# A change to a kernel

A Trainium2 kernel in raw Bass. Each change is traced through the code before it is run; then its result is given, and at the end why.

## The inputs

From the reference program:

~~~python
kernel_name = 'mk_early_fusion_d2_tok_img768_r4_703fcb'
~~~

The reference program's inputs, by name, type and shape:

~~~text
x: float32 [16, 3, 96, 96]
txt: float32 [16, 32, 192]
L0_tok_W: float32 [192, 768]
L0_attn_norm_scale: float32 [192]
L0_attn_norm_bias: float32 [192]
L0_attn_W_attn: float32 [192, 576]
L0_attn_b_attn: float32 [576]
L0_attn_W_proj: float32 [192, 192]
L0_attn_b_proj: float32 [192]
L0_attn_sinks: float32 [12]
L0_attn_rezero: float32 [1]
L0_ffn_Wr: float32 [16, 192]
L0_ffn_W1: float32 [16, 192, 768]
L0_ffn_b1: float32 [16, 768]
L0_ffn_W2: float32 [16, 768, 192]
L0_ffn_b2: float32 [16, 192]
L1_attn_qkv_weight: float32 [576, 192]
L1_attn_qkv_bias: float32 [576]
L1_attn_proj_weight: float32 [192, 192]
L1_attn_proj_bias: float32 [192]
L1_ffn_enc_w: float32 [192, 64]
L1_ffn_enc_b: float32 [64]
L1_ffn_sw_w: float32 [64, 8]
L1_ffn_sw_b: float32 [8]
L1_ffn_w1: float32 [8, 192, 64]
L1_ffn_b1: float32 [8, 64]
L1_ffn_w2: float32 [8, 64, 192]
L1_ffn_b2: float32 [8, 192]
~~~

## The kernel

This version passes the check below. Parts that the changes do not touch are left out, as marked.

~~~python
from contextlib import ExitStack
import concourse.bass as bass
from concourse import mybir
ALU = mybir.AluOpType
ACT = mybir.ActivationFunctionType
F32 = mybir.dt.float32
BF16 = mybir.dt.bfloat16
AX_X = mybir.AxisListType.X
P = 128
B = 16
NPATCH = 36
NTXT = 32
T = NPATCH + NTXT
C = 192
C1 = C - P
HEADS = 12
HD = C // HEADS
SLOT = 32
NG = HEADS // 4
HALF = 6 * T
PF = 6
PAIR = 64 + NPATCH
E0, F0 = 16, 768
E1, R1 = 8, 64
FC = F0 // P
TOK = B * T
TOPK = 2
S = P
NBLK = (TOPK * TOK + E0 * (S - 1)) // S
NPICK = TOPK * B
MAXB = -(-TOK // S)
ROUND = 12582912.0
U32 = mybir.dt.uint32
I32 = mybir.dt.int32
RC = E1 * R1 // P
G4 = 4 * T
EPS = 1e-5
MASKED = -1.0e30
def fusion_kernel(nc, t, out):
    with ExitStack() as ctx:
        def sb(name, shape, dt=F32):
            return ctx.enter_context(nc.sbuf_tensor(name, shape, dt))
        def sem(name):
            return ctx.enter_context(nc.semaphore(name))
        bank = [ctx.enter_context(nc.psum_tensor(f"bank{i}", [P, 512], F32)) for i in range(4)]
        quad = ctx.enter_context(nc.psum_tensor("quad", [P, 4, 512], F32))
# ... lines 47 to 49 left out
        mask16 = sb("mask16", [T, HALF], BF16)
        mask_in = sb("mask_in", [T, T])
        sel = sb("sel", [E1, RC * P])
        rope_in = sb("rope_in", [T, 2, HD])
        rope_c, rope_s = rope_in[:, 0, :], rope_in[:, 1, :]
        patches = sb("patches", [P, B // 2, PF, PAIR])
        w_tok = sb("w_tok", [P, PF, C])
        qkv_w0 = [sb(f"qkv_w0_{l}", [P, 3 * C]) for l in range(2)]
        qkv_w1 = [sb(f"qkv_w1_{l}", [C1 + 1, 3 * C]) for l in range(2)]
        proj_w = [sb(f"proj_w{l}", [P, 2, C]) for l in range(2)]
        proj_b = [sb(f"proj_b{l}", [T, C]) for l in range(2)]
        ln0, ln1 = sb("ln0", [P, 2]), sb("ln1", [C1, 2])
        sinks = sb("sinks", [T, HEADS])
        sinks4 = sb("sinks4", [T, HEADS])
        rezero = sb("rezero", [T, 1])
        router0, router1 = sb("router0", [P, E0]), sb("router1", [C1, E0])
        enc_w0, enc_w1 = sb("enc_w0", [P, R1]), sb("enc_w1", [C1 + 1, R1])
        sw_w = sb("sw_w", [R1 + 1, E1])
        f1_w0, f1_w1 = sb("f1_w0", [P, E1 * R1]), sb("f1_w1", [C1 + 1, E1 * R1])
        f1_w2 = sb("f1_w2", [P, RC, C])
        f1_b2 = sb("f1_b2", [E1, C])
        h = sb("h", [T, B, C])
        stats = sb("stats", [T, B, 6])
        lnv = sb("lnv", [T, 8, B])
        mean, rstd = sb("mean", [T, B]), sb("rstd", [T, B])
        xn = sb("xn", [T, C])
        xT0, xT1 = sb("xT0", [P, T]), sb("xT1", [C1 + 1, T])
        v_all = sb("v_all", [T, B, HEADS, HD])
        v_cur = sb("v_cur", [T, HEADS // 2, 4, HD])
        rope_a, rope_b = sb("rope_a", [T, 2 * HEADS, HD]), sb("rope_b", [T, 2 * HEADS, HD])
        qk = sb("qk", [T, 2 * HEADS, SLOT])
        qT = sb("qT", [P, NG, T])
        kT = sb("kT", [P, NG, 4, T])
        top = sb("top", [T, B, HEADS])
        sink_e = sb("sink_e", [T, B, HEADS])
        sc = sb("sc", [T, HEADS, T])
        pT = sb("pT", [T, HEADS, T])
        prob = sb("prob", [T, HEADS, T])
        den, rden = sb("den", [T, HEADS]), sb("rden", [T, HEADS])
        oT = sb("oT", [P, 2, T])
        XT0, XT1 = sb("XT0", [P, B * T]), sb("XT1", [C1 + 1, B * T])
        encT = sb("encT", [R1 + 1, B * T])
        lg = sb("lg", [T, B, E0])
        r1, r2, r3 = (sb(f"route{i}", [T, B, E0]) for i in range(3))
        one_hot1 = sb("one_hot1", [T, B, E1])
        oneT, oneT16 = sb("oneT", [E1, B * T]), sb("oneT16", [E1, B * T], BF16)
        sel16 = sb("sel16", [E1, RC * P], BF16)
        yT0, yT1 = sb("yT0", [P, G4]), sb("yT1", [C1, G4])
        rs = [sb(f"rs{i}", [T, B]) for i in range(4)]
        iota = sb("iota", [P, P])
        tri_in = sb("tri_in", [T, T])
        tri16, ones16 = sb("tri16", [T, T], BF16), sb("ones16", [T, T], BF16)
        tick, warm = sb("tick", [1, 1]), sb("warm", [1, 1])
        tok1, pad = sb("tok1", [T, 1]), sb("pad", [P, NBLK])
        pick = [sb(f"pick{k}", [T, B, E0]) for k in range(TOPK)]
        gates = sb("gates", [T, TOPK, B])
        picks16 = sb("picks16", [T, B, E0], BF16)
        picked = sb("picked", [T, E0])
        limits = sb("limits", [T, MAXB])
        over = sb("over", [T, E0, MAXB])
        nblk, blk_a, blk_b, first_slot = (sb(x, [T, E0]) for x in ("nblk", "blk_a", "blk_b", "first_slot"))
        place = sb("place", [T, B, E0])
        slot, blk_of, in_blk = (sb(x, [T, TOPK, B]) for x in ("slot", "blk_of", "in_blk"))
        in_hot = sb("in_hot", [T, NPICK, S], BF16)
        blk_hot = sb("blk_hot", [T, NPICK, NBLK], BF16)
        named = sb("named", [T, NPICK, 2, NBLK], BF16)
        passed = sb("passed", [1, NBLK, E0])
        expert_f = sb("expert_f", [1, NBLK])
        expert_i = sb("expert_i", [1, NBLK], I32)
        who = sb("who", [P, 2, NBLK])
        wt = [sb(f"wt{i}", [P, NBLK]) for i in range(4)]
        row_in, row_out = sb("row_in", [P, NBLK], U32), sb("row_out", [P, NBLK], U32)
        idx_in = [sb(f"idx_in{i}", [P, 1], U32) for i in range(2)]
        idx_out = [sb(f"idx_out{i}", [P, 1], U32) for i in range(2)]
        xg = [sb(f"xg{i}", [P, C]) for i in range(2)]
        xs0 = [sb(f"xs0_{i}", [P, S]) for i in range(2)]
        xs1 = [sb(f"xs1_{i}", [C1 + 1, S]) for i in range(2)]
        w1a = [sb(f"w1a{i}", [P, F0]) for i in range(2)]
        w1b = [sb(f"w1b{i}", [C1 + 1, F0]) for i in range(2)]
        w2a = [sb(f"w2a{i}", [P, FC, C]) for i in range(2)]
        b2a = [sb(f"b2a{i}", [P, C]) for i in range(2)]
        hb = [sb(f"hb{i}", [P, FC, S]) for i in range(2)]
        ys = [sb(f"ys{i}", [P, C]) for i in range(2)]
        xn_all = sb("xn_all", [T, B, C])
        yout = v_all[:, :, :, :].rearrange("t b h d -> t b (h d)")
        yk = [yout, xn_all]
        pixels = patches[:, :, :, :].rearrange("p i c n -> p (i c n)")
        hid, gm = (pixels[:, i * RC * G4:(i + 1) * RC * G4].rearrange("p (c n) -> p c n", c=RC) for i in range(2))
        marks = pixels[:, 2 * RC * G4:4 * RC * G4].bitcast(BF16).rearrange("p (c n) -> p c n", c=RC)
        patch_in = [sem(f"patch_in{i}") for i in range(B // 4)]
        tok_in, txt_in, attn_in, late_in = (sem(x) for x in ("tok_in", "txt_in", "attn_in", "late_in"))
        ln_stored, out_sent = (sem(x) for x in ("ln_stored", "out_sent"))
        picks_in = [sem(f"picks_in{i}") for i in range(B // 4)]
        w1_in = [sem(f"w1_in{i}") for i in range(2)]
        w2_in = [sem(f"w2_in{i}") for i in range(2)]
        x_in = [sem(f"x_in{i}") for i in range(2)]
        y_out = [sem(f"y_out{i}") for i in range(2)]
        (pick_done, count_ps, sort_step, who_ready, rb_set, who_ps, rows_ready, idx_set, xg_ps, xs_sb, hid_ps, hid_sb,
         blk_ps, ys_done, moe_done) = (sem(x) for x in (
             "pick_done", "count_ps", "sort_step", "who_ready", "rb_set", "who_ps", "rows_ready", "idx_set", "xg_ps",
             "xs_sb", "hid_ps", "hid_sb", "blk_ps", "ys_done", "moe_done"))
        (filled, patch_ps, patch_sb, stats_done, sqrt_done, ln_step, ln_done, xn_done, xT_ps, xT_sb, v_ps, qk_ps, v_sb,
         rope_mul, qk_done, qkT_ps, q_sb, k_sb, s_ps, top_raw, top_done, s_sub, e_done, sink_done, pT_ps, pT_sb, o_ps,
         den_done, rden_done, p_done, v_set, b_added, oT_sb, y_ps, h_done) = (sem(x) for x in (
             "filled", "patch_ps", "patch_sb", "stats_done", "sqrt_done", "ln_step", "ln_done", "xn_done", "xT_ps",
             "xT_sb", "v_ps", "qk_ps", "v_sb", "rope_mul", "qk_done", "qkT_ps", "q_sb", "k_sb", "s_ps", "top_raw",
             "top_done", "s_sub", "e_done", "sink_done", "pT_ps", "pT_sb", "o_ps", "den_done", "rden_done", "p_done",
             "v_set", "b_added", "oT_sb", "y_ps", "h_done"))
        (f_xT_ps, f_xT_sb, f_hadd, f_enc_ps, f_enc_sb, f_log_ps, f_route, f_exp, oneT_ps, oneT_sb, mark_ps,
         f_hid_ps, f_hid_sb, gm_done, yT_ps, yT_sb, f_y_ps, yout_done) = (sem(x) for x in (
             "f_xT_ps", "f_xT_sb", "f_hadd", "f_enc_ps", "f_enc_sb", "f_log_ps", "f_route", "f_exp", "oneT_ps",
             "oneT_sb", "mark_ps", "f_hid_ps", "f_hid_sb", "gm_done", "yT_ps", "yT_sb", "f_y_ps",
             "yout_done"))
        one16_done, sel_done = sem("one16_done"), sem("sel_done")
        named_done, slot_known = sem("named_done"), sem("slot_known")
        mark_sb = [sem(f"mark_sb{i}") for i in range(2)]
        ln_rows = nc.dram_tensor("ln_rows", (TOK, C), F32, kind="Internal").ap()
        y_rows = nc.dram_tensor("y_rows", (TOPK * TOK + NBLK * S, C), F32, kind="Internal").ap()
        attn_consts = [
            (ident[:, :], t["ident"]),
            (qkv_w0[0][:, :], t["qkv0"][0:P]), (qkv_w1[0][:, :], t["qkv0"][P:C + 1]),
            (ln0[:, :], t["ln0"][0:P]), (ln1[:, :], t["ln0"][P:C]),
            (rope_in[:, :, :], t["rope"]), (mask_in[:, :], t["mask"]), (tri_in[:, :], t["tri"]),
            (proj_w[0][:, 0, :], t["proj0"][0:P]), (proj_w[0][0:C1, 1, :], t["proj0"][P:C]), (proj_b[0][:, :], t["bproj0"].to_broadcast([T, C])),
            (sinks[:, :], t["sinks"].to_broadcast([T, HEADS])), (rezero[:, :], t["rezero"].to_broadcast([T, 1])),
        ]
        late_consts = [
            (router0[:, :], t["wrT"][0:P]), (router1[:, :], t["wrT"][P:C]),
            (iota[:, :], t["iota"].to_broadcast([P, P])),
            (tok1[:, :], t["tok1"]), (pad[:, :], t["pad"]),
            (qkv_w0[1][:, :], t["qkv1"][0:P]), (qkv_w1[1][:, :], t["qkv1"][P:C + 1]),
            (proj_w[1][:, 0, :], t["proj1"][0:P]), (proj_w[1][0:C1, 1, :], t["proj1"][P:C]), (proj_b[1][:, :], t["bproj1"].to_broadcast([T, C])),
            (enc_w0[:, :], t["encw"][0:P]), (enc_w1[:, :], t["encw"][P:C + 1]), (sw_w[:, :], t["sww"]),
            (f1_w0[:, :], t["f1w1"][0:P]), (f1_w1[:, :], t["f1w1"][P:C + 1]),
            (f1_w2[:, :, :], t["f1w2"].rearrange("(c p) n -> p c n", p=P)), (f1_b2[:, :], t["f1b2"]),
            (sel[:, :], t["sel"]),
        ]
        ATTN_IN, LATE_IN = 16 * len(attn_consts), 16 * len(late_consts)
        FILLS = 9
        def blk(m, k):
            return 2 * m + k, k % 2, m + k // 2 + 1
        def positive(x):
            return not isinstance(x, int) or x > 0
        HB, LB = B // 2, B - 4
        TURN_BANKS = [(1, 3), (4, 5)]
        def static_in(s, table):
            return isinstance(s, int) and s in table
        def keep_mark(engine, copy, i):
            engine.wait_ge(mark_ps, i + 1)
            g, c = i // RC, i % RC
            copy(marks[:, c, g * G4:(g + 1) * G4], bank[4 + i % 4][:, 0:G4]).then_inc(mark_sb[i % 2], 1)
        DEPTH = 5
        def in_flight(s, lag):
            return not isinstance(s, int) or lag <= s < B + lag
        block = ctx.enter_context(nc.Block())
        @block.sync
        def _(sp):
            sp.dma_start(w_tok[:, :, :], t["wtokT"]).then_inc(tok_in, 16)
            sp.dma_start(h[NPATCH:T, :, :], t["txt"].rearrange("b n c -> n b c")).then_inc(txt_in, 16)
            for i in range(B // 4):
                sp.dma_start(patches[:, 2 * i:2 * i + 2, :, :], t["patchT"][i]).then_inc(patch_in[i], 16)
            for dst, src in attn_consts:
                sp.dma_start(dst, src).then_inc(attn_in, 16)
            for dst, src in late_consts:
                sp.dma_start(dst, src).then_inc(late_in, 16)
            sp.wait_ge(xn_done, 2 * B)
            sp.dma_start(ln_rows.rearrange("(b t) c -> t b c", b=B), xn_all[:, :, :]).then_inc(ln_stored, 16)
            def expert_of(j):
                e = sp.value_load(expert_i[0:1, bass.ds(j, 1)], min_val=0, max_val=E0 - 1)
                return bass.ds(e, 1)
            def load_first(m, k):
                j, p, u = blk(m, k)
                e = expert_of(j)
                if positive(j - 1):
                    sp.wait_ge(hid_ps, 2 * (j - 1))
                w1 = t["w1"][e, :, :].rearrange("o k f -> (o k) f")
                sp.dma_start(w1a[p][:, :], w1[0:P]).then_inc(w1_in[p], 16)
                sp.dma_start(w1b[p][:, :], w1[P:C + 1]).then_inc(w1_in[p], 16)
            def load_second(m, k):
                j, p, u = blk(m, k)
                e = expert_of(j)
                if positive(j - 1):
                    sp.wait_ge(blk_ps, j - 1)
                    sp.wait_ge(ys_done, j - 1)
                w2 = t["w2"][e, :, :].rearrange("o p n -> (o p) n")
                sp.dma_start(w2a[p][:, :, :].rearrange("p c n -> p (c n)"), w2).then_inc(w2_in[p], 16)
                sp.dma_start(b2a[p][:, :], t["b2"][e, :].to_broadcast([P, C])).then_inc(w2_in[p], 16)
            sp.wait_ge(who_ready, 1)
            load_first(0, 0)
            load_second(0, 0)
            load_first(0, 1)
            load_second(0, 1)
            load_first(0, 2)
            load_first(0, 3)
            load_second(0, 2)
            with sp.Fori(1, NBLK // 2 - 1) as m:
                for k in range(2):
                    load_first(m, k + 2)
                    load_second(m, k + 1)
            load_second(NBLK // 2 - 1, 1)
            for p in range(2):
                sp.wait_ge(y_out[p], 16 * (NBLK // 2))
            sp.wait_ge(f_hadd, B)
            for g in range(B // 4):
                for k in range(TOPK):
                    rows = y_rows[k * TOK + g * G4:k * TOK + (g + 1) * G4].rearrange("(b t) c -> t b c", b=4)
                    sp.dma_start(yk[k][:, 4 * g:4 * g + 4, :], rows).then_inc(picks_in[g], 16)
            for g in range(B // 4):
                sp.wait_ge(yout_done, 4 * g + 4)
                sp.dma_start(out.rearrange("b n c -> n b c")[:, 4 * g:4 * g + 4, :],
                             yout[:, 4 * g:4 * g + 4, :]).then_inc(out_sent, 16)
            sp.wait_ge(out_sent, 16 * (B // 4))
        @block.gpsimd
        def _(pool):
            nc.gpsimd.memset(qk[:, :, :], 0.0).then_inc(filled, 1)
            nc.gpsimd.memset(kT[:, :, :, :], 0.0).then_inc(filled, 1)
            nc.gpsimd.memset(v_cur[:, :, :, :], 0.0).then_inc(filled, 1)
            nc.gpsimd.memset(xT1[:, :], 1.0).then_inc(filled, 1)
            nc.gpsimd.memset(XT1[:, :], 1.0).then_inc(filled, 1)
            nc.gpsimd.memset(encT[:, :], 1.0).then_inc(filled, 1)
            for p in range(2):
                nc.gpsimd.memset(xs1[p][:, :], 1.0).then_inc(filled, 1)
            nc.gpsimd.memset(ones16[:, :], 1.0).then_inc(filled, 1)
            pool.wait_ge(filled, FILLS)
            pool.wait_ge(attn_in, ATTN_IN)
            def attention(l):
                base = l * B
                def set_v(b):
                    pool.wait_ge(v_sb, base + b + 1)
                    if positive(base + b):
                        pool.wait_ge(o_ps, base + b)
                    nc.gpsimd.tensor_copy(v_cur[:, :, ::3, :],
                                          v_all[:, b, :, :].rearrange("p (a two) d -> p a two d", two=2)).then_inc(v_set, 1)
                def add_bias(b):
                    pool.wait_ge(xn_done, 2 * base + b + 1)
                    nc.gpsimd.tensor_tensor(h[:, b, :], h[:, b, :], proj_b[l][:, :], ALU.add).then_inc(b_added, 1)
                def rope_add(b):
                    pool.wait_ge(rope_mul, b + 1)
                    if positive(b):
                        pool.wait_ge(qkT_ps, b)
                    nc.gpsimd.tensor_tensor(qk[:, :, 0:HD], rope_a[:, :, :], rope_b[:, :, :],
                                            ALU.add).then_inc(qk_done, 1)
                def divide(b):
                    pool.wait_ge(rden_done, base + b + 1)
                    if positive(base + b):
                        pool.wait_ge(pT_ps, base + b)
                    nc.gpsimd.tensor_tensor(prob[:, :, :], sc[:, :, :],
                                            rden[:, :].unsqueeze(2).to_broadcast([T, HEADS, T]),
                                            ALU.mult).then_inc(p_done, 1)
                def step(s):
                    if in_flight(s, 3):
                        set_v(s - 3)
                    if in_flight(s, 0):
                        add_bias(s)
                    if l == 0 and in_flight(s, 0):
                        rope_add(s)
                    if in_flight(s, 2):
                        divide(s - 2)
                for s in range(DEPTH + 1):
                    step(s)
                with pool.Fori(DEPTH + 1, B - 1, 2) as s:
                    step(s)
                    step(s + 1)
                for s in range(B, B + DEPTH):
                    step(s)
            pool.wait_ge(rb_set, 1)
            attention(0)
            def add_ln(b):
                pool.wait_ge(xn_done, B + b + 1)
                nc.gpsimd.tensor_tensor(h[:, b, :], h[:, b, :], xn_all[:, b, :], ALU.add).then_inc(f_hadd, 1)
            with pool.Fori(0, B) as b:
                add_ln(b)
            pool.wait_ge(late_in, LATE_IN)
            nc.gpsimd.tensor_copy(sel16[:, :], sel[:, :]).then_inc(sel_done, 1)
            pool.wait_ge(slot_known, 2)
            nc.gpsimd.tensor_tensor(named[:, :, 0, :], blk_hot[:, :, :],
                                    tok1[:, 0:1].unsqueeze(2).to_broadcast([T, NPICK, NBLK]), ALU.mult).then_inc(named_done, 1)
            nc.gpsimd.tensor_tensor(named[:, :, 1, :], blk_hot[:, :, :],
                                    iota[0:T, 0:NPICK].unsqueeze(2).to_broadcast([T, NPICK, NBLK]),
                                    ALU.mult).then_inc(named_done, 1)
            def take_waits():
                nc.gpsimd.tensor_tensor(tick[:, :], tok1[0:1, 0:1], tok1[0:1, 0:1], ALU.add)
            def fetch(m, k, n):
                j, p, u = blk(m, k)
                if positive(u - 1):
                    pool.wait_ge(x_in[p], 16 * (u - 1))
                    pool.wait_ge(xg_ps, j - 1)
                pool.wait_ge(rows_ready, 1)
                nc.gpsimd.tensor_copy(idx_in[p][:, :], row_in[:, bass.ds(j, 1)]).then_inc(idx_set, 1)
                pool.wait_ge(idx_set, n)
                pool.wait_ge(ln_stored, 16)
                take_waits()
                nc.gpsimd.indirect_dma_start(xg[p][:, :], None, ln_rows,
                                             bass.IndirectOffsetOnAxis(idx_in[p][:, 0:1], 0)).then_inc(x_in[p], 16)
            def store(m, k, n):
                j, p, u = blk(m, k)
                if positive(u - 1):
                    pool.wait_ge(y_out[p], 16 * (u - 1))
                pool.wait_ge(rows_ready, 1)
                nc.gpsimd.tensor_copy(idx_out[p][:, :], row_out[:, bass.ds(j, 1)]).then_inc(idx_set, 1)
                pool.wait_ge(idx_set, n)
                pool.wait_ge(ys_done, j + 1)
                take_waits()
                nc.gpsimd.indirect_dma_start(y_rows, bass.IndirectOffsetOnAxis(idx_out[p][:, 0:1], 0), ys[p][:, :],
                                             None).then_inc(y_out[p], 16)
            for k in range(4):
# ... lines 356 to 367 left out
        def _(act):
            def sqrt_var(k, lo, hi):
                act.wait_ge(ln_step, 10 * k + 5)
                nc.scalar.activation(lnv[:, 5, lo:hi], lnv[:, 4, lo:hi], ACT.Sqrt).then_inc(sqrt_done, 1)
            def attention(l, before):
                base = l * B
                def evac_qk(b):
                    act.wait_ge(qkT_ps, base + b + 1)
                    act.wait_ge(s_ps, 2 * (base + b))
                    nc.scalar.copy(qT[:, :, :], bank[3][:, 0:NG * T]).then_inc(q_sb, 1)
                    for j in range(4):
                        nc.scalar.copy(kT[SLOT * j:SLOT * j + SLOT, :, j, :],
                                       bank[3][SLOT * j:SLOT * j + SLOT, NG * T:2 * NG * T]).then_inc(k_sb, 1)
                def evac_x(b):
                    act.wait_ge(xT_ps, base + b + 1)
                    act.wait_ge(v_ps, base + b)
                    if l == 0:
                        nc.scalar.activation(xT0[:, :], bank[0][:, 0:T], ACT.Identity, bias=ln0[:, 1:2],
                                             scale=ln0[:, 0:1]).then_inc(xT_sb, 1)
                        nc.scalar.activation(xT1[0:C1, :], bank[0][0:C1, T:2 * T], ACT.Identity, bias=ln1[:, 1:2],
                                             scale=ln1[:, 0:1]).then_inc(xT_sb, 1)
                    else:
                        nc.scalar.copy(xT0[:, :], bank[0][:, 0:T]).then_inc(xT_sb, 1)
                        nc.scalar.copy(xT1[0:C1, :], bank[0][0:C1, T:2 * T]).then_inc(xT_sb, 1)
                def evac_p(b):
                    act.wait_ge(pT_ps, base + b + 1)
                    if positive(base + b):
                        act.wait_ge(o_ps, base + b)
                    nc.scalar.copy(pT[:, :, :].rearrange("p (j h) q -> p j (h q)", j=2),
                                   quad[0:T, 2:4, 0:HALF]).then_inc(pT_sb, 1)
                def evac_o(b):
                    act.wait_ge(o_ps, base + b + 1)
                    if positive(base + b):
                        act.wait_ge(y_ps, base + b)
                    nc.scalar.copy(oT[:, 0, :], bank[2][:, C:C + T])
                    nc.scalar.copy(oT[0:C1, 1, :], bank[2][0:C1, C + T:C + 2 * T]).then_inc(oT_sb, 1)
                def exp(b):
                    act.wait_ge(s_sub, base + b + 1)
                    nc.scalar.activation(sc[:, :, :], sc[:, :, :], ACT.Exp, scale=0.25).then_inc(e_done, 1)
                    if l == 0:
                        nc.scalar.activation(sink_e[:, b, :], sink_e[:, b, :], ACT.Exp,
                                             scale=0.25).then_inc(sink_done, 1)
                def evac_v(b):
                    act.wait_ge(v_ps, base + b + 1)
                    nc.scalar.copy(v_all[:, b, :, 0:HD],
                                   bank[2][0:T, 0:C].rearrange("p (h d) -> p h d", d=HD)).then_inc(v_sb, 1)
                def step(s):
                    if static_in(s, before):
                        before[s]()
                    if in_flight(s, 4):
                        evac_p(s - 4)
                    if in_flight(s, 0):
                        evac_x(s)
                    if in_flight(s, 4):
                        evac_o(s - 4)
                    if in_flight(s, 1):
                        evac_qk(s - 1)
                    if in_flight(s, 2):
                        exp(s - 2)
                    if in_flight(s, 0):
                        evac_v(s)
# ... lines 429 to 435 left out
            def keep_rows(l, g):
                a, c = TURN_BANKS[g % 2]
                act.wait_ge(f_xT_ps, 4 * l + g + 1)
                nc.scalar.copy(XT0[:, g * G4:(g + 1) * G4], bank[a][:, 0:G4]).then_inc(f_xT_sb, 1)
                nc.scalar.copy(XT1[0:C1, g * G4:(g + 1) * G4], bank[c][0:C1, 0:G4]).then_inc(f_xT_sb, 1)
            act.wait_ge(filled, FILLS)
            nc.scalar.activation(warm[:, :], ones16[0:1, 0:1], ACT.Sqrt)
            sqrt_var(0, 0, HB)
            act.wait_ge(attn_in, ATTN_IN)
# ... lines 445 to 451 left out
            def keep_block(m, k):
                j, p, u = blk(m, k)
                act.wait_ge(xg_ps, j + 1)
                if positive(j - 1):
                    act.wait_ge(hid_ps, 2 * (j - 1))
                nc.scalar.copy(xs0[p][:, :], bank[0][:, 0:S]).then_inc(xs_sb, 1)
                nc.scalar.copy(xs1[p][0:C1, :], bank[0][0:C1, S:2 * S]).then_inc(xs_sb, 1)
            def gelu_block(m, k):
                j, p, u = blk(m, k)
                if positive(j - 1):
                    act.wait_ge(blk_ps, j - 1)
                act.wait_ge(hid_ps, 2 * j + 1)
                nc.scalar.activation(hb[p][:, 0:4, :].rearrange("p c s -> p (c s)"), bank[1 + 2 * p][:, 0:4 * S],
                                     ACT.Gelu).then_inc(hid_sb, 1)
                act.wait_ge(hid_ps, 2 * j + 2)
                nc.scalar.activation(hb[p][:, 4:6, :].rearrange("p c s -> p (c s)"), bank[2 + 2 * p][:, 0:2 * S],
                                     ACT.Gelu).then_inc(hid_sb, 1)
# ... lines 469 to 483 left out
            def keep_code(g):
                act.wait_ge(f_enc_ps, g + 1)
                nc.scalar.copy(encT[0:R1, g * G4:(g + 1) * G4], bank[6 + g % 2][0:R1, 0:G4]).then_inc(f_enc_sb, 1)
# ... lines 487 to 497 left out
            def gelus(g):
                if positive(g):
                    act.wait_ge(gm_done, RC * g)
                for c in range(RC):
                    act.wait_ge(f_hid_ps, g * RC + c + 1)
                    nc.scalar.activation(hid[:, c, :], bank[c][:, 0:G4], ACT.Gelu).then_inc(f_hid_sb, 1)
            def keep_yT(g):
                act.wait_ge(yT_ps, 2 * g + 1)
                if positive(g):
                    act.wait_ge(f_y_ps, 2 * g)
                nc.scalar.copy(yT0[:, :], bank[6][:, 0:G4]).then_inc(yT_sb, 1)
                act.wait_ge(yT_ps, 2 * g + 2)
                nc.scalar.copy(yT1[:, :], bank[7][0:C1, 0:G4]).then_inc(yT_sb, 1)
# ... lines 511 to 520 left out
        def _(dve):
            def row_stats(b):
                nc.vector.bn_stats(stats[:, b, :], h[:, b, :]).then_inc(stats_done, 1)
# ... lines 524 to 548 left out
            def normalise(b, n, also=None):
                if n is not None:
                    dve.wait_ge(xT_ps, n)
                nc.vector.tensor_scalar(xn[:, :], h[:, b, :], mean[:, bass.ds(b, 1)], rstd[:, bass.ds(b, 1)],
                                        ALU.subtract, ALU.mult).then_inc(xn_done, 1)
            def normalise_all(phase, lo, hi):
                for b in range(lo, hi):
                    nc.vector.tensor_scalar(xn_all[:, b, :], h[:, b, :], mean[:, b:b + 1], rstd[:, b:b + 1],
                                            ALU.subtract, ALU.mult).then_inc(xn_done, 1)
            def attention(l, after):
# ... lines 559 to 574 left out
                def rope(b):
                    dve.wait_ge(qk_ps, base + b + 1)
                    x = bank[1][0:T, 0:2 * C].rearrange("p (h d) -> p h d", d=HD)
                    if l == 1:
                        dve.wait_ge(qkT_ps, base + b)
                        nc.vector.tensor_copy(qk[:, :, 0:HD], x).then_inc(rope_mul, 1)
                        return
                    if not isinstance(b, int) or b:
# ... lines 583 to 590 left out
                def residual(b):
                    dve.wait_ge(y_ps, base + b + 1)
                    dve.wait_ge(b_added, base + b + 1)
                    y = bank[0][0:T, 2 * T:2 * T + C]
                    if l == 0:
                        nc.vector.scalar_tensor_tensor(h[:, b, :], y, rezero[:, 0:1], h[:, b, :], ALU.mult,
                                                       ALU.add).then_inc(h_done, 1)
                    else:
                        nc.vector.tensor_tensor(h[:, b, :], y, h[:, b, :], ALU.add).then_inc(h_done, 1)
                    dve.wait_ge(h_done, base + b + 1)
                    row_stats(b)
                def row_sum(b):
                    dve.wait_ge(e_done, base + b + 1)
                    nc.vector.tensor_reduce(den[:, :], sc[:, :, :], AX_X, ALU.add).then_inc(den_done, 1)
                    if l == 0:
                        dve.wait_ge(den_done, 2 * b + 1)
                        dve.wait_ge(sink_done, b + 1)
                        nc.vector.tensor_tensor(den[:, :], den[:, :], sink_e[:, b, :], ALU.add).then_inc(den_done, 1)
                        dve.wait_ge(den_done, 2 * b + 2)
                    else:
                        dve.wait_ge(den_done, 2 * B + b + 1)
                    nc.vector.reciprocal(rden[:, :], den[:, :]).then_inc(rden_done, 1)
                def step(s):
                    if in_flight(s, 2):
                        row_max(s - 2)
                    if in_flight(s, 0):
                        rope(s)
                    if in_flight(s + 1, 0):
                        normalise(s + 1, base + s + 1)
                    if in_flight(s, 2):
                        row_sum(s - 2)
                    if in_flight(s, 4):
                        residual(s - 4)
                    if static_in(s, after):
                        after[s]()
# ... lines 626 to 645 left out
            dve.wait_ge(attn_in, ATTN_IN)
            dve.wait_ge(filled, FILLS)
            nc.vector.tensor_copy(ident16[:, :], ident[0:T, 0:T])
            nc.vector.tensor_copy(mask16[:, :].rearrange("p (h k) -> p h k", k=T),
# ... lines 650 to 653 left out
            def ln_early(k, phase):
                ln(k, phase, 0, LB)
                normalise_all(phase, 0, HB)
            def ln_late(k, phase):
                normalise_all(phase, HB, LB)
                ln(k, phase, LB, B)
                normalise_all(phase, LB, B)
# ... lines 661 to 694 left out
            def link(ins):
                steps[0] += 1
                ins.then_inc(sort_step, 1)
                dve.wait_ge(sort_step, steps[0])
# ... lines 699 to 730 left out
            tt(blk_hot[:, :, :], flat(blk_of, NBLK), iota[0:T, 0:NBLK].unsqueeze(1).to_broadcast([T, NPICK, NBLK]),
               ALU.is_equal).then_inc(slot_known, 2)
            tt(in_hot[:, :, :], flat(in_blk, S), iota[0:T, :].unsqueeze(1).to_broadcast([T, NPICK, S]),
               ALU.is_equal).then_inc(who_ready, 1)
# ... lines 735 to 746 left out
            def finish_block(m, k):
                j, p, u = blk(m, k)
                if positive(u - 1):
                    dve.wait_ge(y_out[p], 16 * (u - 1))
                dve.wait_ge(w2_in[p], 32 * u)
                dve.wait_ge(blk_ps, j + 1)
                nc.vector.tensor_tensor(ys[p][:, :], bank[5 + p][:, 0:C], b2a[p][:, :], ALU.add).then_inc(ys_done, 1)
# ... lines 754 to 759 left out
            def add_picks(g):
                dve.wait_ge(picks_in[g], 16 * TOPK)
                for k in range(TOPK):
                    for j in range(4):
                        b = 4 * g + j
                        if k:
                            dve.wait_ge(moe_done, 8 * g + j + 1)
                        nc.vector.scalar_tensor_tensor(h[:, b, :], yk[k][:, b, :], gates[:, k, b:b + 1], h[:, b, :],
                                                       ALU.mult, ALU.add).then_inc(moe_done, 1)
                for j in range(4):
                    dve.wait_ge(moe_done, 8 * g + 5 + j)
                    row_stats(4 * g + j)
# ... lines 772 to 776 left out
            dve.wait_ge(f_log_ps, 2 * B)
            logit1 = bank[2][0:T, 0:B * E1].rearrange("p (b e) -> p b e", e=E1)
            q1, q2, q3 = (x[:, :, 0:E1] for x in (r1, r2, r3))
            nexp1 = iota[0:T, 0:E1].unsqueeze(1).to_broadcast([T, B, E1])
            nc.vector.tensor_reduce(rs[0][:, :], logit1, AX_X, ALU.max).then_inc(f_route, 1)
            dve.wait_ge(f_route, 7)
            nc.vector.tensor_tensor(q2, logit1, bc(rs[0][:, :], E1), ALU.is_lt).then_inc(f_route, 1)
            nc.vector.tensor_tensor(q1, logit1, bc(rs[0][:, :], E1), ALU.subtract).then_inc(f_route, 1)
            dve.wait_ge(f_route, 9)
            nc.vector.scalar_tensor_tensor(q3, q2, float(E0), nexp1, ALU.mult, ALU.add).then_inc(f_route, 1)
            dve.wait_ge(f_route, 10)
            nc.vector.tensor_reduce(rs[1][:, :], q3, AX_X, ALU.min).then_inc(f_route, 1)
            dve.wait_ge(f_route, 11)
            nc.vector.tensor_tensor(one_hot1[:, :, :], nexp1, bc(rs[1][:, :], E1), ALU.is_equal).then_inc(f_route, 1)
            dve.wait_ge(f_exp, 2)
            nc.vector.tensor_reduce(rs[2][:, :], q1, AX_X, ALU.add).then_inc(f_route, 1)
            dve.wait_ge(f_route, 13)
            nc.vector.reciprocal(rs[3][:, :], rs[2][:, :]).then_inc(f_route, 1)
            dve.wait_ge(f_route, 14)
            for g in range(B // 4):
                dve.wait_ge(oneT_sb, g + 1)
                nc.vector.tensor_copy(oneT16[:, g * G4:(g + 1) * G4], oneT[:, g * G4:(g + 1) * G4]).then_inc(one16_done, 1)
            for i in range(1, 16, 2):
                keep_mark(dve, nc.vector.tensor_copy, i)
            dve.wait_ge(mark_sb[0], 8)
            def mask_hidden(g):
                if positive(g):
                    dve.wait_ge(yT_ps, 2 * g)
                for c in range(RC):
                    dve.wait_ge(f_hid_sb, g * RC + c + 1)
                    nc.vector.tensor_tensor(gm[:, c, :], hid[:, c, :], marks[:, c, bass.ds(g * G4, G4)],
                                            ALU.mult).then_inc(gm_done, 1)
            def finish(g):
                for j in range(4):
                    dve.wait_ge(f_y_ps, 2 * g + j // 2 + 1)
                    b = 4 * g + j
                    nc.vector.scalar_tensor_tensor(yout[:, b, :], bank[4 + j // 2][0:T, (j % 2) * C:(j % 2 + 1) * C],
                                                   rs[3][:, bass.ds(b, 1)], h[:, b, :], ALU.mult,
                                                   ALU.add).then_inc(yout_done, 1)
            mask_hidden(0)
            for g in range(1, B // 4):
                mask_hidden(g)
                finish(g - 1)
            finish(B // 4 - 1)
        @block.tensor
        def _(pe):
            mm = nc.tensor.matmul
            def product(dst, pairs, last):
                for i, (lhsT, rhs) in enumerate(pairs):
                    ins = mm(dst, lhsT, rhs, start=(i == 0), stop=(i == len(pairs) - 1))
                if last is not None:
                    ins.then_inc(last, 1)
            def turn_x(b, n, frees):
                pe.wait_ge(xn_done, n)
                for free, free_at in frees:
                    if not isinstance(free_at, int) or free_at > 0:
                        pe.wait_ge(free, free_at)
                nc.tensor.transpose(bank[0][:, 0:T], xn[:, 0:P], ident[0:T, 0:T])
                nc.tensor.transpose(bank[0][0:C1, T:2 * T], xn[:, P:C], ident[0:T, 0:T]).then_inc(xT_ps, 1)
            def turn_rows(l, g):
                a, c = TURN_BANKS[g % 2]
                pe.wait_ge(xn_done, (2 * l + 1) * B + 4 * g + 4)
                if g >= 2:
                    pe.wait_ge(f_xT_sb, 8 * l + 2 * (g - 1))
                for j in range(4):
                    b = 4 * g + j
                    nc.tensor.transpose(bank[a][:, j * T:(j + 1) * T], xn_all[:, b, 0:P], ident[0:T, 0:T])
                    ins = nc.tensor.transpose(bank[c][0:C1, j * T:(j + 1) * T], xn_all[:, b, P:C], ident[0:T, 0:T])
                ins.then_inc(f_xT_ps, 1)
            def attention(l, after):
                base = l * B
                def turn_qk(b):
                    if l == 0:
                        pe.wait_ge(qk_done, b + 1)
                    else:
                        pe.wait_ge(rope_mul, base + b + 1)
                    pe.wait_ge(q_sb, base + b)
                    pe.wait_ge(k_sb, 4 * (base + b))
                    for g in range(2 * NG):
                        ins = nc.tensor.transpose(bank[3][:, g * T:(g + 1) * T],
                                                  qk[:, 4 * g:4 * g + 4, :].rearrange("p h d -> p (h d)"),
                                                  ident[0:T, 0:T])
                    ins.then_inc(qkT_ps, 1)
                def turn_p(b):
                    pe.wait_ge(p_done, base + b + 1)
                    pe.wait_ge(pT_sb, base + b)
                    for i in range(HEADS):
                        ins = nc.tensor.transpose(bank[6 + i // 6][0:T, (i % 6) * T:(i % 6 + 1) * T], prob[:, i, :],
                                                  ident[0:T, 0:T])
                    ins.then_inc(pT_ps, 1)
                def scores(b):
                    pe.wait_ge(q_sb, base + b + 1)
                    pe.wait_ge(k_sb, 4 * (base + b + 1))
                    pe.wait_ge(s_sub, base + b)
                    parts = [(0, 0, 4, 0), (1, 0, 2, 0), (1, 2, 4, 1), (2, 0, 4, 1)]
                    for g, a, z, half in parts:
                        col = (4 * g + a) * T - half * HALF
                        first = (g, a) in ((0, 0), (1, 2))
                        ins = mm(bank[4 + half][0:T, col:col + (z - a) * T], qT[:, g, :],
                                 kT[:, g, a:z, :].rearrange("p h t -> p (h t)"), start=True, stop=(l == 1),
                                 skip_group_check=True)
                        if l == 0:
                            ins = mm(bank[4 + half][0:T, col:col + (z - a) * T], ident16[:, :],
                                     mask16[:, 0:(z - a) * T], start=False, stop=True, skip_group_check=True)
                        if z * T + 4 * g * T - half * HALF == HALF:
                            ins.then_inc(s_ps, 1)
                def qk_product(b):
                    pe.wait_ge(xT_sb, 2 * (base + b + 1))
                    pe.wait_ge(rope_mul, base + b)
                    product(bank[1][0:T, 0:2 * C], [(xT0[:, :], qkv_w0[l][:, 0:2 * C]), (xT1[:, :], qkv_w1[l][:, 0:2 * C])],
                            qk_ps)
                def v_product(b):
                    pe.wait_ge(v_sb, base + b)
                    if positive(base + b - 3):
                        pe.wait_ge(oT_sb, base + b - 3)
                    product(bank[2][0:T, 0:C], [(xT0[:, :], qkv_w0[l][:, 2 * C:]), (xT1[:, :], qkv_w1[l][:, 2 * C:])], v_ps)
                def project(b):
                    pe.wait_ge(oT_sb, base + b + 1)
                    pe.wait_ge(xT_sb, 2 * (base + (min(b + 5, B) if isinstance(b, int) else b + 5)))
                    if positive(base + b):
                        pe.wait_ge(h_done, base + b)
                    product(bank[0][0:T, 2 * T:2 * T + C],
                            [(oT[:, 0, :], proj_w[l][:, 0, :]), (oT[0:C1, 1, :], proj_w[l][0:C1, 1, :])], y_ps)
                def values(b):
                    pe.wait_ge(pT_sb, base + b + 1)
                    pe.wait_ge(v_set, base + b + 1)
                    pe.wait_ge(v_sb, base + (min(b + 4, B) if isinstance(b, int) else b + 4))
                    if positive(base + b):
                        pe.wait_ge(oT_sb, base + b)
                    for h0 in range(HEADS):
                        pair, half = h0 // 2, h0 % 2
                        at, col = SLOT * (pair % 4), C + (pair // 4) * T
                        ins = mm(bank[2][at:at + SLOT, col:col + T],
                                 v_cur[:, pair, 2 * half:2 * half + 2, :].rearrange("p a d -> p (a d)"),
                                 pT[:, h0, :], start=(half == 0), stop=(half == 1))
                    ins.then_inc(o_ps, 1)
                def step(s):
                    if in_flight(s, 2):
                        scores(s - 2)
                    if in_flight(s, 0):
                        turn_x(s, 2 * l * B + s + 1, [(xT_sb, 2 * (base + s)), (h_done, base + s - 4)])
                    if in_flight(s, 4):
                        values(s - 4)
                    if in_flight(s, 1):
                        turn_qk(s - 1)
                    if in_flight(s, 0):
                        qk_product(s)
                    if in_flight(s, 0):
                        v_product(s)
                    if in_flight(s, 4):
                        project(s - 4)
                    if in_flight(s, 3):
                        turn_p(s - 3)
                    if static_in(s, after):
                        after[s]()
                for s in range(DEPTH + 1):
                    step(s)
                with pe.Fori(DEPTH + 1, B - 1, 2) as s:
                    step(s)
                    step(s + 1)
                for s in range(B, B + DEPTH):
                    step(s)
            pe.wait_ge(tok_in, 16)
            for i in range(B // 2):
                if i >= 4:
                    pe.wait_ge(patch_sb, i - 3)
                pe.wait_ge(patch_in[i // 2], 16)
                product(bank[i % 4][0:PAIR, 0:C], [(patches[:, i, c, :], w_tok[:, c, :]) for c in range(PF)], patch_ps)
            pe.wait_ge(patch_sb, B // 2)
            pe.wait_ge(attn_in, ATTN_IN)
            pe.wait_ge(filled, FILLS)
            attention(0, {B + 2: lambda: (turn_rows(0, 0), turn_rows(0, 1))})
            pe.wait_ge(late_in, LATE_IN)
            def route0(g):
                pe.wait_ge(f_xT_sb, 2 * (g + 1))
                for b in range(4 * g, 4 * g + 4):
                    cols = slice(b * T, (b + 1) * T)
                    product(bank[2][0:T, b * E0:(b + 1) * E0],
                            [(XT0[:, cols], router0[:, :]), (XT1[0:C1, cols], router1[:, :])], f_log_ps)
            route0(0)
            route0(1)
            turn_rows(0, 2)
            turn_rows(0, 3)
            route0(2)
            route0(3)
            pe.wait_ge(pick_done, 11)
            picks = picks16[:, :, :].rearrange("p b e -> p (b e)")
            product(bank[1][0:T, 0:B * E0], [(ones16[:, :], picks)], count_ps)
            mm(bank[0][0:T, 0:B * E0], tri16[:, :], picks, start=True, stop=False, skip_group_check=True)
            for b in range(B - 1):
                later = picks16[:, b:b + 1, :].to_broadcast([T, B - 1 - b, E0])
                ins = mm(bank[0][0:T, (b + 1) * E0:B * E0].rearrange("p (b e) -> p b e", e=E0), ones16[:, :], later,
                         start=False, stop=True, skip_group_check=True)
            ins.then_inc(count_ps, 1)
            pe.wait_ge(who_ready, 2)
            pe.wait_ge(named_done, 2)
            names3 = named[:, :, :, :].rearrange("p i x j -> p i (x j)")
            for i in range(NPICK):
                ins = mm(bank[2][:, 0:2 * NBLK], in_hot[:, i, :], names3[:, i, :], start=(i == 0), stop=(i == NPICK - 1))
            ins.then_inc(who_ps, 1)
            def turn_block(m, k):
                j, p, u = blk(m, k)
                pe.wait_ge(x_in[p], 16 * u)
                if positive(j):
                    pe.wait_ge(xs_sb, 2 * j)
                nc.tensor.transpose(bank[0][:, 0:S], xg[p][:, 0:P], ident[:, :])
                nc.tensor.transpose(bank[0][0:C1, S:2 * S], xg[p][:, P:C], ident[:, :]).then_inc(xg_ps, 1)
            def hidden_block(m, k):
                j, p, u = blk(m, k)
                pe.wait_ge(w1_in[p], 32 * u)
                pe.wait_ge(xs_sb, 2 * j + 2)
                if positive(j - 1):
                    pe.wait_ge(hid_sb, 2 * (j - 1))
                for c in range(FC):
                    cols = slice(c * P, (c + 1) * P)
                    product(bank[1 + 2 * p + c // 4][:, (c % 4) * S:(c % 4 + 1) * S],
                            [(w1a[p][:, cols], xs0[p][:, :]), (w1b[p][:, cols], xs1[p][:, :])],
                            hid_ps if c in (3, FC - 1) else None)
            def down_block(m, k):
                j, p, u = blk(m, k)
                pe.wait_ge(w2_in[p], 32 * u)
                pe.wait_ge(hid_sb, 2 * j + 2)
                if positive(j - 1):
                    pe.wait_ge(ys_done, j - 1)
                product(bank[5 + p][:, 0:C], [(hb[p][:, c, :], w2a[p][:, c, :]) for c in range(FC)], blk_ps)
            turn_block(0, 0)
            turn_block(0, 1)
            hidden_block(0, 0)
            for k in range(1, 3):
                turn_block(0, k + 1)
                hidden_block(0, k)
                down_block(0, k - 1)
            with pe.Fori(1, NBLK // 2 - 1) as m:
                for k in range(1, 3):
                    turn_block(m, k + 1)
                    hidden_block(m, k)
                    down_block(m, k - 1)
            hidden_block(NBLK // 2 - 1, 1)
            down_block(NBLK // 2 - 1, 0)
            down_block(NBLK // 2 - 1, 1)
            attention(1, {B + 2: lambda: (turn_rows(1, 0), turn_rows(1, 1))})
            def encode(g):
                pe.wait_ge(f_xT_sb, 8 + 2 * (g + 1))
                if g >= 2:
                    pe.wait_ge(f_enc_sb, g - 1)
                cols = slice(g * G4, (g + 1) * G4)
                product(bank[6 + g % 2][0:R1, 0:G4], [(enc_w0[:, :], XT0[:, cols]), (enc_w1[:, :], XT1[:, cols])], f_enc_ps)
            def route1(g):
                pe.wait_ge(f_enc_sb, g + 1)
                for b in range(4 * g, 4 * g + 4):
                    product(bank[2][0:T, b * E1:(b + 1) * E1], [(encT[:, b * T:(b + 1) * T], sw_w[:, :])], f_log_ps)
            def hidden(g, own):
                cols = bass.ds(g * G4, G4)
                for c in range(RC):
                    if positive(g):
                        pe.wait_ge(f_hid_sb, (g - 1) * RC + c + 1)
                    if own is not None and c == 2:
                        pe.wait_ge(*own)
                    product(bank[c][:, 0:G4], [(f1_w0[:, c * P:(c + 1) * P], XT0[:, cols]),
                                               (f1_w1[:, c * P:(c + 1) * P], XT1[:, cols])], f_hid_ps)
            def down(g):
                pe.wait_ge(gm_done, (g + 1) * RC)
                cols = bass.ds(g * G4, G4)
                for k, (lo, hi) in enumerate([(0, P), (P, C)]):
                    if positive(g):
                        pe.wait_ge(yT_sb, 2 * (g - 1) + k + 1)
                    product(bank[6 + k][0:hi - lo, 0:G4], [(f1_w2[:, c, lo:hi], gm[:, c, :]) for c in range(RC)]
                            + [(f1_b2[:, lo:hi], oneT[:, cols])], yT_ps)
            def turn_back(g):
                pe.wait_ge(yT_sb, 2 * (g + 1))
                for j in range(4):
                    if positive(g):
                        pe.wait_ge(yout_done, 4 * (g - 1) + 2 * (j // 2) + 2)
                    tok = slice(j * T, (j + 1) * T)
                    dst = bank[4 + j // 2]
                    nc.tensor.transpose(dst[0:T, (j % 2) * C:(j % 2) * C + P], yT0[:, tok], ident[:, :])
                    ins = nc.tensor.transpose(dst[0:T, (j % 2) * C + P:(j % 2 + 1) * C], yT1[:, tok], ident[0:C1, 0:C1])
                    if j % 2:
                        ins.then_inc(f_y_ps, 1)
            encode(0)
            encode(1)
            turn_rows(1, 2)
            route1(0)
            turn_rows(1, 3)
            route1(1)
            encode(2)
            encode(3)
            route1(2)
            route1(3)
            hidden(0, (f_route, 9))
            pe.wait_ge(f_route, 12)
            for g in range(B // 4):
                for j in range(4):
# ... lines 1070 to 1087 left out
def _layout(inputs):
# ... lines 1089 to 1092 left out
    x = a["x"].reshape(B, 3, hp, 16, hp, 16).transpose(1, 3, 5, 0, 2, 4).reshape(PF, P, B // 2, 2, NPATCH)
    patch = np.zeros((PF, P, B // 2, PAIR), x.dtype)
    patch[..., :NPATCH] = x[..., 0, :]
    patch[..., PAIR - NPATCH:] = x[..., 1, :]
    patch = patch.transpose(1, 2, 0, 3).reshape(P, B // 4, 2, PF, PAIR).transpose(1, 0, 2, 3, 4)
    def with_bias(w, b):
        return f(np.concatenate([w, b.reshape(1, -1)]))
# ... lines 1100 to 1125 left out
    d["pad"] = f(TOPK * TOK + np.arange(NBLK * S, dtype=np.float32).reshape(NBLK, S).T)
    sel = np.zeros((E1, RC * P), np.float32)
    for e in range(E1):
        sel[e, e * R1:(e + 1) * R1] = 1.0
    d["sel"] = sel
    return d
def kernel(**inputs):
# ... lines 1133 to 1138 left out
    for name, a in data.items():
        arrays[f"in_{name}_dram"] = a
        aps[name] = nc.dram_tensor(f"in_{name}_dram", a.shape, _mybir.dt.from_np(a.dtype), kind="ExternalInput").ap()
    out = nc.dram_tensor("out_0_dram", (B, T, C), F32, kind="ExternalOutput").ap()
# ... lines 1143 to 1146 left out
~~~

## The check

Each version is built for the chip and then run in the instruction-level simulator with its race detector on. The run must end, and the outputs must be finite and agree with the reference within bounds. A version can fail by a data race, a semaphore race, a deadlock, NaN or inf, wrong values, a read of memory that it has not written, or a refusal by the build. The simulator fills memory that was never written with NaN and refuses most reads of bytes that still belong to an earlier tile. The race detector takes semaphore waits and drains, with what follows from them, as order. Queue order serves between TensorE's matmuls and transposes, except in the row-tile case below; on another engine it does not order a compute instruction's write after an earlier compute instruction's read, whatever the distance. It also counts as data races, when nothing orders them, two engines on one PSUM bank and 32-partition quadrant, reads included; two matmuls from different row tiles of one tiling mode into one bank and quadrant; and two Pool instructions in which different Q7 cores both read or both write the same 16 partitions, the cores being counted from each operand's start partition. A wait on an engine's compute instruction covers its earlier compute instructions. Most reads of SBUF or PSUM bytes last written under another tensor's name are refused, padding included.

## Change 1, to the kernel above

~~~diff
--- before.py
+++ after.py
@@ -826,6 +826,10 @@
                     ins = mm(dst, lhsT, rhs, start=(i == 0), stop=(i == len(pairs) - 1))
                 if last is not None:
                     ins.then_inc(last, 1)
+            def keep_warm(n, spare):
+                for _ in range(n):
+                    mm(bank[spare][0:T, 0:512], ones16[:, 0:T], qk[:, 0:8, :].bitcast(BF16).rearrange("p h d -> p (h d)"),
+                       start=True, stop=True)
             def turn_x(b, n, frees):
                 pe.wait_ge(xn_done, n)
                 for free, free_at in frees:
@@ -936,6 +940,8 @@
                     step(s + 1)
                 for s in range(B, B + DEPTH):
                     step(s)
+            pe.wait_ge(filled, FILLS)
+            keep_warm(12, 7)
             pe.wait_ge(tok_in, 16)
             for i in range(B // 2):
                 if i >= 4:
@@ -968,12 +974,15 @@
                 ins = mm(bank[0][0:T, (b + 1) * E0:B * E0].rearrange("p (b e) -> p b e", e=E0), ones16[:, :], later,
                          start=False, stop=True, skip_group_check=True)
             ins.then_inc(count_ps, 1)
+            pe.wait_ge(slot_known, 2)
+            keep_warm(16, 7)
             pe.wait_ge(who_ready, 2)
             pe.wait_ge(named_done, 2)
             names3 = named[:, :, :, :].rearrange("p i x j -> p i (x j)")
             for i in range(NPICK):
                 ins = mm(bank[2][:, 0:2 * NBLK], in_hot[:, i, :], names3[:, i, :], start=(i == 0), stop=(i == NPICK - 1))
             ins.then_inc(who_ps, 1)
+            keep_warm(22, 7)
             def turn_block(m, k):
                 j, p, u = blk(m, k)
                 pe.wait_ge(x_in[p], 16 * u)
@@ -1014,6 +1023,7 @@
             hidden_block(NBLK // 2 - 1, 1)
             down_block(NBLK // 2 - 1, 0)
             down_block(NBLK // 2 - 1, 1)
+            keep_warm(50, 7)
             attention(1, {B + 2: lambda: (turn_rows(1, 0), turn_rows(1, 1))})
             def encode(g):
                 pe.wait_ge(f_xT_sb, 8 + 2 * (g + 1))
~~~

### Trace

1. The hunks:
 - Hunk 1 defines `keep_warm(n, spare)`: n matmuls into `bank[spare][0:T, 0:512]`, with stationary `ones16[:, 0:T]` and moving `qk[:, 0:8, :]` bitcast to BF16.
 - Hunk 2 waits `filled` for FILLS, then issues 12 into bank 7 before the patch products.
 - Hunk 3 waits `slot_known` for 2, issues 16 before the `who_ready` wait, and issues 22 after `who_ps`.
 - Hunk 4 issues 50 after the last `down_block`, before `attention(1, ...)`.

2. Shapes. `qk` is [68, 24, 32] F32. Eight heads give 256 fp32, which is 512 bf16 per partition. `ones16` is [68, 68] BF16. The output is [68, 512] fp32, exactly 2 KiB, one bank. Both operands are bf16 in SBUF on 68 partitions starting at 0. These shapes are legal for TensorE.

3. Could the wait in hunk 2 hang? The Pool memsets carrying `filled` are qk, kT, v_cur, xT1, XT1, encT, two xs1 and ones16. That makes 9 = FILLS, and no wait precedes them. The first 12 matmuls therefore read zeros and ones written under those names.

4. Does a later write of `qk` race with the first call? `rope_add(0)` waits `rope_mul` 1. The DVE's `rope(0)` waits `qk_ps` 1, which comes from a PE product behind all 12. A wait on that instruction covers the earlier ones, so the order is closed.

5. Could `slot_known` hang or race? The DVE adds 2 in one increment on `blk_hot`, so only that increment reaches 2. PE has already raised `count_ps` in `ins.then_inc(count_ps, 1)` before it waits. The DVE sort lines are partly left out. The printed `blk_hot` line precedes `who_ready`, on which PE already waited, so the new wait asks for nothing later than the old one.

6. Who uses bank 7 around hunk 3? In layer 0, `turn_p` writes banks 6 and 7 and `evac_p` reads `quad[0:T, 2:4, 0:HALF]`. The binding of bank[4..7] to `quad` lies in left-out lines, but the two uses agree with it. The last read is `evac_p(15)`; `values(15)` on PE waits `pT_sb` for 16, so that read is over. `route0` uses bank 2. `turn_rows` uses 1, 3, 4 and 5. Counts use 0 and 1. Blocks use 0, 1 to 4, and `bank[5 + p]`, which is 5 or 6. No printed ACT or DVE read of bank 7 falls there.

7. Are the `qk` reads of calls 2 to 4 ordered? The last layer 0 writer is `rope_add(15)`, seen by PE through `pe.wait_ge(qk_done, b + 1)` at 16. The next writer is the layer 1 `rope(0)`, a DVE copy after `dve.wait_ge(qk_ps, base + b + 1)` = 17. That product is issued behind the 16, 22 and 50. No race there.

8. Is anything else overwritten? In layer 1, `turn_p` rewrites columns 0 to 407 of bank 7 before `evac_p` reads exactly those. The Trainium skill's PSUM page says VectorE and ScalarE leave the written bits alone and a first matmul clears only its own bank and quadrants. Bank 7 holds no open group at any call, so sums elsewhere are safe. All K here are 68 or more rows from partition 0, so no different row tile appears.

9. What values does the bitcast give? At call 1, all zeros. At call 2, `qk[:, h, 0:16]` holds layer 0's last rope results, fp32 values from `rope_a + rope_b`. Each fp32 becomes two bf16. The high half is an ordinary truncation. The low half is the bottom 16 mantissa bits, which can be any pattern.

10. Can a low half be non-finite? bf16 has its exponent in bits 14 to 7; all ones means inf or NaN. For arbitrary low mantissas this has chance 1/256. The slice holds 68 × 8 × 16 = 8704 such low halves, so about 34 are expected; having none is practically impossible. `rope_a` and `rope_b` are F32 tiles and the x source is an fp32 PSUM product, so the low bits are not cleared.

11. What follows? Each matmul sums 68 partitions with weight one. A column holding an inf or NaN yields inf or NaN in `bank[7][0:T, col]`. There are 8 × 16 = 128 low-half columns, and roughly 30 would be affected. This occurs in the 16 matmuls, and again in the 22 and the 50, because `qk` stays unchanged. The output is not touched, since step 8 shows the bank is rewritten. The values are nevertheless non-finite on the way, on every schedule.

12. Weighing: ordering, banks, semaphores and shapes close. The certain event is a non-finite operand and product at the second `keep_warm`. The forecast is NaN or inf met on the way; the residual doubt is whether the run tolerates it in a scratch bank that nobody reads.

Verdict before the run: it produces NaN or inf (chance of passing: 19 in 100).

### Result

The version produced NaN or inf.

~~~text
NonfiniteError: qk has 26 nan elements, 0.07467830882352941%
~~~

## Trying a fix

Steps 9 and 10 found it: the message's 26 nan elements are 0.0747% of 34816 = 68 × 512, the bitcast view of `qk`. The moving operand must be finite BF16 at every call; `ones16`, filled before the first call, supplies that.

~~~diff
--- before.py
+++ after.py
@@ -829,6 +829,6 @@
             def keep_warm(n, spare):
                 for _ in range(n):
-                    mm(bank[spare][0:T, 0:512], ones16[:, 0:T], qk[:, 0:8, :].bitcast(BF16).rearrange("p h d -> p (h d)"),
-                       start=True, stop=True)
+                    mm(bank[spare][0:T, 0:7 * T].rearrange("p (a b) -> p a b", b=T), ones16[:, 0:T],
+                       ones16[:, :].unsqueeze(1).to_broadcast([T, 7, T]), start=True, stop=True)
             def turn_x(b, n, frees):
                 pe.wait_ge(xn_done, n)
~~~

Every operand element is now 1.0 and every product 68. The wait on `filled` orders the only printed write of `ones16` first. The broadcast names 7 × 68 = 476 columns, inside one bank, and its form resembles the `picks16` product. The risks are refusal of the unsqueezed moving pattern and a left-out access to bank 7. Both look small, because the printed uses of that bank are ordered and the failed run reached real data in `qk`. Chance of passing: 90 in 100.

The patched version passed the check.

The run confirms that the product with `ones16` on both sides is accepted and that nothing else in the change fails the check; it was not run on a chip. The patch cures the fault: all four calls stay, with no live data reinterpreted and no wait added. It gives up 36 columns, since each matmul writes 476 instead of 512. The four calls share one definition, so no other place needs mending.

## Why change 1 failed

The deciding rule comes from the message: a non-finite element in a matmul operand stops the run, even when nobody reads the product. Before the change, the printed reads of `qk` took its words as fp32, so the low mantissa bits never stood as numbers of their own.

On a chip the outputs should be unharmed (not run): `turn_p` overwrites the columns of bank 7 that `evac_p` reads.

The trace in hindsight. The forecast was right. Step 10 decided it, and step 9 supplied the split into halves; step 3 correctly cleared the first call.

Step 8's "All K here are 68 or more rows" holds for `keep_warm` and for the transposes of `turn_p`, but is false if read of the whole kernel: `hidden_block` contracts over `w1b`, which has C1 + 1 = 65 rows, and `project` has a K of C1 = 64. Neither goes to bank 7, but `encode` (65 rows) and `down` (8 rows, `f1_b2`) later do. The verdict rests on the non-finite operand, so it is unaffected, and the patched version passed with the same use of bank 7.

Steps 6 and 8 rest on the left-out `quad` binding, step 5 partly on left-out sort lines, and step 10 on left-out `rope` lines. The result settles step 12's doubt: the check objects even though the products are scratch.

To carry over. When a change feeds a matmul with a live fp32 buffer bitcast to bf16, ask what the low halves hold at each call and not just the first: arbitrary mantissa bits include NaN and inf patterns, and this check refuses them even when the result is never used.
